# Reordering the start-up and the hand-over from attention to the expert layer in a fused attention and mixture-of-experts kernel with hand-written semaphores

A Trainium2 kernel in raw Bass, reviewed for correctness before it was run.

## The reference

~~~python
import numpy as np
import jax
import jax.numpy as jnp
def _softmax(x, axis=-1):
    return jax.nn.softmax(x, axis=axis)
def _gelu(x):
    return jax.nn.gelu(x, approximate=True)
def _silu(x):
    return jax.nn.silu(x)
def _sigmoid(x):
    return jax.nn.sigmoid(x)
def _layernorm(x, axis=-1, eps=1e-05):
    m = jnp.mean(x, axis=axis, keepdims=True)
    v = jnp.var(x, axis=axis, keepdims=True)
    return (x - m) / jnp.sqrt(v + eps)
def _scatter_add(tgt, idx, src, axis=0):
    return tgt.at[idx].add(src)
def _segment_sum(src, seg, n):
    return jax.ops.segment_sum(src, seg, n)
kernel_name = 'mk_flamingo_gated_d1_seqx_r8_0f1e99'
def setup_inputs(seed: int=0):
    np.random.seed(seed)
    _w = jnp.asarray
    def _rec_inputs():
        import jax
        import jax.numpy as jnp
        _rk = jax.random.key(seed)
        x = -0.0002928 + 1 * jax.random.normal(jax.random.fold_in(_rk, 1), (16, 128, 128), jnp.float32)
        _lenS = 128 - jax.random.randint(jax.random.fold_in(_rk, 7), (16,), 0, max(1, 128 // 4) + 1, jnp.int32)
        _lenS2 = 128 - jax.random.randint(jax.random.fold_in(_rk, 8), (16,), 0, max(1, 128 // 4) + 1, jnp.int32)
        _ctx_1024P = jax.random.normal(jax.random.fold_in(_rk, 11), (16, 16, 128), jnp.float32)
        _ctx_1024c = jax.random.dirichlet(jax.random.fold_in(_rk, 511), 0.3 * jnp.ones((16,), jnp.float32), (16, 128))
        _ctx_1024t = jnp.einsum('bsk,bkd->bsd', _ctx_1024c, _ctx_1024P)
        _ctx_1024t = _ctx_1024t * jax.lax.rsqrt(jnp.mean(jnp.square(_ctx_1024t)) + 1e-12) * 0.953939
        ctx_1024 = -1.39393e-06 + 0.999914 * (_ctx_1024t + 0.3 * jax.random.normal(jax.random.fold_in(_rk, 611), (16, 128, 128), jnp.float32))
        _validS = jnp.arange(128)[None, :] < _lenS[:, None]
        _validS2 = jnp.arange(128)[None, :] < _lenS2[:, None]
        _causal = jnp.tril(jnp.ones((128, 128), dtype=bool))
        mask_SxS2_bk0 = jnp.logical_not(jnp.broadcast_to(_validS2[0:1, :], (128, 128)))
        _g = jax.random.normal(jax.random.fold_in(_rk, 9001), (2, 1), jnp.float32)
        _g = jnp.sign(_g) * jnp.maximum(jnp.abs(_g), 1.0) + (_g == 0) * 1.0
        g_xattn = _g[0]
        g_ffn = _g[1]
        return (x, ctx_1024, mask_SxS2_bk0, g_xattn, g_ffn)
    x, ctx_1024, mask_SxS2_bk0, g_xattn, g_ffn = _rec_inputs()
    def _L0_xattn_setup():
        import jax, jax.numpy as jnp
        import numpy as np
        D_MODEL = 128
        N_HEADS = 16
        D_HEAD = D_MODEL // N_HEADS
        B, S = (2, 256)
        key = jax.random.key(seed)
        ks = jax.random.split(key, 7)
        query = jax.random.normal(ks[0], (B, S, D_MODEL), dtype=jnp.float32)
        k_in = jax.random.normal(ks[1], (B, S, D_MODEL), dtype=jnp.float32)
        v_in = jax.random.normal(ks[2], (B, S, D_MODEL), dtype=jnp.float32)
        mask = jnp.tril(jnp.ones((S, S), dtype=bool))
        scale = 1.0 / np.sqrt(D_MODEL)
        Wq = jax.random.normal(ks[3], (D_MODEL, D_MODEL), dtype=jnp.float32) * scale
        Wk = jax.random.normal(ks[4], (D_MODEL, D_MODEL), dtype=jnp.float32) * scale
        Wv = jax.random.normal(ks[5], (D_MODEL, D_MODEL), dtype=jnp.float32) * scale
        Wo = jax.random.normal(ks[6], (D_MODEL, D_MODEL), dtype=jnp.float32) * scale
        return {'query': query, 'key': k_in, 'value': v_in, 'mask': mask, 'Wq': Wq, 'Wk': Wk, 'Wv': Wv, 'Wo': Wo}
    _L0_xattn_all = _L0_xattn_setup()
    _L0_xattn_in = {k: v for k, v in _L0_xattn_all.items() if k in ('Wq', 'Wk', 'Wv', 'Wo')}
    del _L0_xattn_all
    def _L0_ffn_setup():
        import jax, jax.numpy as jnp
        import numpy as np
        B, S, H, E, K = (2, 128, 128, 8, 2)
        F = 4 * H
        key = jax.random.key(seed)
        ks = jax.random.split(key, 8)
        std = 0.02
        return {'x': jax.random.normal(ks[0], (B, S, H), jnp.float32), 'gate_w': jax.random.normal(ks[1], (E, H), jnp.float32) * (std / np.sqrt(H)), 'gate_bias': jnp.zeros((E,), jnp.float32), 'Wu': jax.random.normal(ks[2], (E, F, H), jnp.float32) * std, 'bu': jnp.zeros((E, F), jnp.float32), 'Wd': jax.random.normal(ks[3], (E, H, F), jnp.float32) * std, 'bd': jnp.zeros((E, H), jnp.float32), 'sWu': jax.random.normal(ks[4], (F, H), jnp.float32) * std, 'sbu': jnp.zeros((F,), jnp.float32), 'sWd': jax.random.normal(ks[5], (H, F), jnp.float32) * std, 'sbd': jnp.zeros((H,), jnp.float32)}
    _L0_ffn_all = _L0_ffn_setup()
    _L0_ffn_in = {k: v for k, v in _L0_ffn_all.items() if k in ('gate_w', 'gate_bias', 'Wu', 'bu', 'Wd', 'bd', 'sWu', 'sbu', 'sWd', 'sbd')}
    del _L0_ffn_all
    return {'x': x, 'ctx_1024': ctx_1024, 'mask_SxS2_bk0': mask_SxS2_bk0, 'g_xattn': g_xattn, 'g_ffn': g_ffn, 'L0_xattn_Wq': _L0_xattn_in['Wq'], 'L0_xattn_Wk': _L0_xattn_in['Wk'], 'L0_xattn_Wv': _L0_xattn_in['Wv'], 'L0_xattn_Wo': _L0_xattn_in['Wo'], 'L0_ffn_gate_w': _L0_ffn_in['gate_w'], 'L0_ffn_gate_bias': _L0_ffn_in['gate_bias'], 'L0_ffn_Wu': _L0_ffn_in['Wu'], 'L0_ffn_bu': _L0_ffn_in['bu'], 'L0_ffn_Wd': _L0_ffn_in['Wd'], 'L0_ffn_bd': _L0_ffn_in['bd'], 'L0_ffn_sWu': _L0_ffn_in['sWu'], 'L0_ffn_sbu': _L0_ffn_in['sbu'], 'L0_ffn_sWd': _L0_ffn_in['sWd'], 'L0_ffn_sbd': _L0_ffn_in['sbd']}
def reference(x, ctx_1024, mask_SxS2_bk0, g_xattn, g_ffn, L0_xattn_Wq, L0_xattn_Wk, L0_xattn_Wv, L0_xattn_Wo, L0_ffn_gate_w, L0_ffn_gate_bias, L0_ffn_Wu, L0_ffn_bu, L0_ffn_Wd, L0_ffn_bd, L0_ffn_sWu, L0_ffn_sbu, L0_ffn_sWd, L0_ffn_sbd):
    import jax
    import jax.numpy as jnp
    def _L0_xattn_ref(query, key, value, mask, Wq, Wk, Wv, Wo):
        import jax, jax.numpy as jnp
        import numpy as np
        D_MODEL = 128
        N_HEADS = 16
        D_HEAD = D_MODEL // N_HEADS
        B, S = (2, 256)
        b, sq, d = query.shape
        q = (query @ Wq.T).reshape(b, sq, N_HEADS, D_HEAD).transpose(0, 2, 1, 3)
        k = (key @ Wk.T).reshape(b, -1, N_HEADS, D_HEAD).transpose(0, 2, 1, 3)
        v = (value @ Wv.T).reshape(b, -1, N_HEADS, D_HEAD).transpose(0, 2, 1, 3)
        scores = jnp.einsum('bhqd,bhkd->bhqk', q, k) / jnp.sqrt(jnp.float32(D_HEAD))
        scores = jnp.where(mask[None, None, :, :], scores, jnp.float32(-1000000000.0))
        attn = jax.nn.softmax(scores, axis=-1)
        ctx = jnp.einsum('bhqk,bhkd->bhqd', attn, v)
        ctx = ctx.transpose(0, 2, 1, 3).reshape(b, sq, d)
        return ctx @ Wo.T
    def _L0_ffn_ref(x, gate_w, gate_bias, Wu, bu, Wd, bd, sWu, sbu, sWd, sbd):
        import jax, jax.numpy as jnp
        import numpy as np
        B, S, H, E, K = (2, 128, 128, 8, 2)
        F = 4 * H
        b, s, h = x.shape
        x_flat = x.reshape(-1, h)
        T = x_flat.shape[0]
        scores = jax.nn.sigmoid(x_flat @ gate_w.T + gate_bias)
        top_scores, top_idx = jax.lax.top_k(scores, K)
        top_scores = top_scores / (top_scores.sum(-1, keepdims=True) + 1e-06)
        w = jnp.zeros((T, E), x.dtype).at[jnp.arange(T)[:, None], top_idx].add(top_scores)
        h1 = jnp.einsum('th,efh->etf', x_flat, Wu) + bu[:, None, :]
        a1 = jax.nn.gelu(h1, approximate=False)
        y = jnp.einsum('etf,ehf->eth', a1, Wd) + bd[:, None, :]
        combined = jnp.einsum('te,eth->th', w, y)
        sh = jax.nn.gelu(x_flat @ sWu.T + sbu, approximate=False)
        shared = (sh @ sWd.T + sbd) * 0.1
        return (combined + shared).reshape(b, s, h)
    x = x + jnp.tanh(g_xattn[0]) * _L0_xattn_ref(_layernorm(x, axis=-1), ctx_1024, ctx_1024, mask_SxS2_bk0, L0_xattn_Wq, L0_xattn_Wk, L0_xattn_Wv, L0_xattn_Wo)
    x = x + jnp.tanh(g_ffn[0]) * _L0_ffn_ref(_layernorm(x, axis=-1), L0_ffn_gate_w, L0_ffn_gate_bias, L0_ffn_Wu, L0_ffn_bu, L0_ffn_Wd, L0_ffn_bd, L0_ffn_sWu, L0_ffn_sbu, L0_ffn_sWd, L0_ffn_sbd)
    return x
_drawn_inputs = setup_inputs
def setup_inputs(seed=0):
    import zlib
    import numpy as np
    out = dict(_drawn_inputs(seed))
    spreads = {'L0_ffn_gate_bias': (0.0, 0.1),
     'L0_ffn_bu': (0.0, 0.551),
     'L0_ffn_bd': (0.0, 0.1),
     'L0_ffn_sbu': (0.0, 0.8),
     'L0_ffn_sbd': (0.0, 0.8)}
    factors = {'L0_ffn_sWu': 8.0, 'L0_ffn_sWd': 8.0}
    for name, (base, spread) in spreads.items():
        noise = np.random.default_rng([zlib.crc32(name.encode()), seed]).standard_normal(out[name].shape)
        drawn = base * np.exp(spread * noise) if base else spread * noise
        out[name] = jnp.asarray(drawn.astype(out[name].dtype))
    for name, factor in factors.items():
        out[name] = (out[name] * factor).astype(out[name].dtype)
    return out
~~~

## The kernel before

This version passed the check below.

Parts that the change does not touch are left out, as marked.

~~~python
from contextlib import ExitStack
import concourse.bass as bass
import concourse.mybir as mybir
import numpy as np
def build(nc, x_in, ctxT_in, mask_in, g_x_in, g_f_in, wqkvo_in, wffn_in, bu_in, bd_in, gate_wT_in, gate_b_in,
          ident_in, earlier_in, out_dram):
    f32, f32r, bf16, fp16, u8 = (mybir.dt.float32, mybir.dt.float32r, mybir.dt.bfloat16, mybir.dt.float16,
                                 mybir.dt.uint8)
    ALU, ACT, AX = mybir.AluOpType, mybir.ActivationFunctionType, mybir.AxisListType
    NB, SEQ, D = x_in.shape
    HEADS, DH = 16, D // 16
    E1 = wffn_in.shape[1] // 2
    E = E1 - 1
    GB = 4
    NG = NB // GB
    TOK = GB * SEQ
    HU = 4
    UB = HEADS // HU
    UN = GB * UB
    PARTS = ((0, 0), (1, 0), (0, 1))
    KR = len(PARTS) * HU * DH
    VC = 3 * DH + 1
    FC = wffn_in.shape[2] // D
    CH = E1 * FC
    EPS, MASKED, TINY = 1e-5, 1e9, 1e-6
    QSCALE = float(1.0 / np.sqrt(np.float32(DH)))
    SHARED_WEIGHT = 0.1
    qk_dram = nc.dram_tensor("qk_dram", (4, D, NB * SEQ), f32, kind="Internal").ap()
    w_dram = nc.dram_tensor("w_dram", (NG, E, TOK), f32, kind="Internal").ap()
    ctx = ExitStack()
    with ctx:
        def sb(name, shape, dt):
            return ctx.enter_context(nc.sbuf_tensor(name, shape, dt))
        def sem(name):
            return ctx.enter_context(nc.semaphore(name))
        bank = [ctx.enter_context(nc.psum_tensor(f"bank{i}", [128, 512], f32)) for i in range(8)]
# ... lines 37 to 97 left out
        sig = sb("sig", [128, GB, E], f32)
        compare = wqkvo[:, :].rearrange("p (a t e f) -> p a t e f", a=2, t=GB, e=E)
        beats, ties = compare[:, 0], compare[:, 1]
        rank = sb("rank", [128, GB, E], f32)
        sig_top = sb("sig_top", [128, GB, E], f32)
        top_sum = sb("top_sum", [128, GB], f32)
        inv_top = sb("inv_top", [128, GB], f32)
        weight = sb("weight", [128, GB, E1], f32)
        weightT = sb("weightT", [E1, TOK], f32)
        act = ctxT[:, :].rearrange("p (s n) -> p s n", s=4)
        moe = w_raw[:, 1, :]
        result = w_raw[:, 0, :].rearrange("p (b d) -> p b d", b=GB)
        s_mask, s_ident, s_small, s_wa, s_x0, s_xrest = sem("mask_in"), sem("ident_in"), sem("small_in"), sem("wa_in"), sem("x0_in"), sem("xrest_in")
        s_wraw = [sem("wraw_even"), sem("wraw_odd")]
        s_k_out, s_q_out = sem("k_out"), sem("q_out")
        s_qpack = [sem("q_pack_even"), sem("q_pack_odd")]
        s_kpack, s_kpack_first = [sem("k_pack_even"), sem("k_pack_odd")], sem("k_pack_first")
        s_wt_out, s_wall, s_out = sem("weightT_out"), sem("weight_all_in"), sem("out")
        s_pool0, s_mk, s_wah, s_wal, s_tanh, s_ib = (sem("pool_constants"), sem("mask_done"), sem("wa_hi"), sem("wa_lo"),
                                                    sem("tanh_done"), sem("identb_done"))
        s_kzero = sem("k_pack_zero")
        s_wh, s_wl = sem("ffn_w_hi"), sem("ffn_w_lo")
        s_mv, s_ve, s_pw, s_rs = sem("mean_var_p"), sem("var_eps_p"), sem("pow_p"), sem("inv_std_p")
        s_xn, s_xT, s_xh, s_xl = sem("xn_p"), sem("xnT_psum"), sem("xnT_hi"), sem("xnT_lo")
        s_ch, s_cl, s_q, s_k, s_v = sem("cT_hi"), sem("cT_lo"), sem("q_psum"), sem("k_psum"), sem("v_psum")
        s_qh, s_ql, s_kh, s_kl = sem("q_hi"), sem("q_lo"), sem("k_hi"), sem("k_lo")
        s_vh, s_vr, s_vm, s_vl = sem("v_high"), sem("v_rest"), sem("v_mid"), sem("v_low")
        s_s, s_mx, s_ex, s_t, s_ph, s_pl, s_pv = (sem("scores"), sem("neg_max"), sem("exps"), sem("probT"),
                                                  sem("probT_hi"), sem("probT_lo"), sem("pv"))
        s_os, s_on, s_oT, s_oh, s_ol, s_o, s_x2 = (sem("o_sum"), sem("o_norm"), sem("oT"), sem("oT_hi"), sem("oT_lo"),
                                                   sem("wo_out"), sem("residual"))
        s_mv2, s_ve2, s_rs2, s_xn2, s_xT2 = (sem("mean_var_f"), sem("var_eps_f"), sem("inv_std_f"),
                                                    sem("xn_f"), sem("xnT_f"))
        s_fh, s_fl, s_fh2, s_fl2 = sem("ffnT_hi_tile"), sem("ffnT_lo_tile"), sem("ffnT_hi"), sem("ffnT_lo")
# ... lines 132 to 150 left out
        def load_k_part(engine, j, h, c, loaded):
            for n in range(HU):
                src = qk_dram[2 + PARTS[c][1], :, bass.ds(j * TOK + h * 2 * SEQ, 2 * SEQ)].rearrange(
                    "(g n d) t -> n d g t", g=UB, n=HU)[n]
                p = DH * (HU * c + n)
                engine.dma_start(k_pack[p:p + DH, h, :, n, :].bitcast(f32), src).then_inc(loaded, 16)
        block = ctx.enter_context(nc.Block())
        @block.sync
        def _(sp):
            xv = x_in.rearrange("b p d -> p b d")
            sp.dma_start(x[:, 0:GB, :], xv[:, 0:GB, :]).then_inc(s_x0, 16)
            sp.dma_start(ctxT[:, 0:TOK], ctxT_in[:, 0:TOK]).then_inc(s_x0, 16)
            sp.dma_start(wqkvo[:, :], wqkvo_in).then_inc(s_wa, 16)
            sp.dma_start(identf[:, :], ident_in).then_inc(s_ident, 16)
            sp.dma_start(mask8[:, :], mask_in).then_inc(s_mask, 16)
            sp.dma_start(gates[:, 0:1], g_x_in.partition_broadcast(128)).then_inc(s_small, 16)
            sp.dma_start(gates[:, 1:2], g_f_in.partition_broadcast(128)).then_inc(s_small, 16)
            sp.dma_start(earlier[:, :], earlier_in.partition_broadcast(128)).then_inc(s_small, 16)
            sp.dma_start(gate_b[:, :], gate_b_in.partition_broadcast(128)).then_inc(s_small, 16)
            sp.dma_start(gate_w[:, :], gate_wT_in).then_inc(s_small, 16)
            sp.dma_start(bu[:, :], bu_in).then_inc(s_small, 16)
            sp.dma_start(bd[:, :], bd_in).then_inc(s_small, 16)
            sp.dma_start(x[:, GB:NB, :], xv[:, GB:NB, :]).then_inc(s_xrest, 16)
            sp.dma_start(ctxT[:, TOK:NB * SEQ], ctxT_in[:, TOK:NB * SEQ]).then_inc(s_xrest, 16)
            def store_k(j):
                sp.wait_ge(s_kl, j + 1)
                sp.dma_start(qk_dram[2:4, :, at(j, TOK)].rearrange("a r t -> r a t"),
                             k_parts.bitcast(f32)).then_inc(s_k_out, 16)
            def store_q(j):
                sp.wait_ge(s_ql, j + 1)
                for part, tile in ((1, q_lo), (0, q_hi)):
                    sp.dma_start(qk_dram[part, :, at(j, TOK)], tile.bitcast(f32)).then_inc(s_q_out, 16)
            def load_k(j, h):
                for c in range(len(PARTS)):
# ... lines 185 to 214 left out
            def weights_round(j):
                sp.wait_ge(s_wTs, j + 1)
                sp.dma_start(w_dram[bass.ds(j, 1), :, :].rearrange("a e t -> (a e) t"),
                             weightT[1:E1, :]).then_inc(s_wt_out, 16)
# ... lines 219 to 232 left out
        def _(pool):
# ... lines 234 to 241 left out
            pool.wait_ge(s_pool0, 5)
            pool.wait_ge(s_mk, 1)
            def context_low(j):
                pool.wait_ge(s_ch, j + 1)
                g.tensor_tensor(cT_lo, ctxT[:, at(j, TOK)], cT_hi.bitcast(f32), ALU.subtract).then_inc(s_cl, 1)
            def norm_scale(j):
                pool.wait_ge(s_ve, j + 1)
                g.tensor_tensor(inv_std[:, :], var_eps[:, :], minus_half[:, :], ALU.pow).then_inc(s_pw, 1)
                pool.wait_ge(s_pw, j + 1)
                g.tensor_tensor(inv_std_open[:, :], inv_std[:, :], row_open[:, 0:1].broadcast_to([128, GB]),
                                ALU.mult).then_inc(s_rs, 1)
            def rows(a, n=TOK // DH):
                return a.rearrange("p (n d) -> p n d", n=n)
            def v_rounds(j):
                mid = v_parts[:, at(j, GB), :, DH:2 * DH].rearrange("p b h d -> p (b h) d")
                low = v_parts[:, at(j, GB), :, 2 * DH:3 * DH].rearrange("p b h d -> p (b h) d")
                pool.wait_ge(s_vr, j + 1)
                g.tensor_tensor(mid, rows(wqkvo[:, :]), rows(ones[:, :]), ALU.mult).then_inc(s_vm, 1)
                pool.wait_ge(s_vm, j + 1)
                g.tensor_tensor(low, rows(wqkvo[:, :]), mid, ALU.subtract).then_inc(s_vl, 1)
            def load_w(n, k):
                g.dma_start(w_raw[:, k:k + 1, :], wffn_in[:, bass.ds(n, 1), :]).then_inc(s_wraw[k], 16)
            def split_w(n, k, uses):
                pool.wait_ge(s_wraw[k], 16 * uses)
                hi, lo = w_hi[:, bass.ds(n, 1), :], w_lo[:, bass.ds(n, 1), :]
                g.tensor_tensor(hi, w_raw[:, k:k + 1, :], ones[:, :].rearrange("p (a n) -> p a n", a=1),
                                ALU.mult).then_inc(s_wh, 1)
                pool.wait_ge(s_wh, n + 1)
                g.tensor_tensor(lo, w_raw[:, k:k + 1, :], hi.bitcast(f32), ALU.subtract).then_inc(s_wl, 1)
            per_group = 2 * E1 // (NG - 1)
            def split_beside(k, last):
                for m in range(per_group):
                    n = k * per_group + m
                    split_w(n, m % 2, k * (per_group // 2) + m // 2 + 1)
                    if not (last and m >= per_group - 2):
                        pool.wait_ge(s_wl, n + 1)
                        load_w(n + 2, m % 2)
            context_low(0)
            norm_scale(0)
            g.memset(k_pack[:, 1, :, :, :].bitcast(f32), 0.0).then_inc(s_kzero, 1)
            pool.wait_ge(s_k_out, 16)
            load_k_part(pool, 0, 0, len(PARTS) - 1, s_kpack_first)
            v_rounds(0)
            for k in range(2):
                load_w(k, k)
            with pool.Fori(0, NG - 2) as k:
                context_low(k + 1)
                norm_scale(k + 1)
                split_beside(k, False)
                v_rounds(k + 1)
            context_low(NG - 1)
            norm_scale(NG - 1)
            split_beside(NG - 2, True)
            v_rounds(NG - 1)
# ... lines 296 to 315 left out
            inverse_std(0)
            exp_gate(0)
            stage_f(0, True)
            with pool.Fori(1, NG - 1) as i:
                stage_f(i, True)
            stage_f(NG - 1, False)
        @block.scalar
        def _(act_e):
            a = nc.scalar
            act_e.wait_ge(s_wa, 16)
            a.activation(wqkvo_hi[:, :], wqkvo[:, :], ACT.Copy).then_inc(s_wah, 1)
            def context_high(j):
                if not isinstance(j, int) or j:
                    act_e.wait_ge(s_xrest, 32)
                else:
                    act_e.wait_ge(s_x0, 32)
                wait(act_e, s_v, j)
                a.activation(cT_hi, ctxT[:, at(j, TOK)], ACT.Copy).then_inc(s_ch, 1)
            def k_high(j, bk):
                act_e.wait_ge(s_k, j + 1)
                wait(act_e, s_k_out, 16 * j)
                a.activation(k_hi, bk[:, :], ACT.Copy).then_inc(s_kh, 1)
            def xn_high(j, bk):
                act_e.wait_ge(s_xT, j + 1)
                a.activation(xnT_hi[:, :], bk[:, :], ACT.Copy).then_inc(s_xh, 1)
            def v_high(j, bk):
                act_e.wait_ge(s_v, j + 1)
                a.activation(v_parts[:, at(j, GB), :, 0:DH],
                             bk[:, :].rearrange("p (b h d) -> p b h d", b=GB, h=HEADS), ACT.Copy).then_inc(s_vh, 1)
            def q_high(j, bk):
                act_e.wait_ge(s_q, j + 1)
                wait(act_e, s_q_out, 32 * j)
                a.activation(q_hi, bk[:, :], ACT.Copy, scale=QSCALE).then_inc(s_qh, 1)
            context_high(0)
            k_high(0, bank[2])
            xn_high(0, bank[0])
            q_high(0, bank[1])
            v_high(0, bank[3])
            act_e.wait_ge(s_small, 16 * 7)
            a.activation(tanh_gates[:, :], gates[:, :], ACT.Tanh).then_inc(s_tanh, 1)
            a.activation(gate_hi[:, :], gate_w[:, :], ACT.Copy).then_inc(s_tanh, 1)
            def exps(n, u):
                act_e.wait_ge(s_mx, n + 1)
                wait(act_e, s_t, n - 1)
# ... lines 360 to 363 left out
            def step(i, u, more):
# ... lines 365 to 368 left out
                wait(act_e, s_pv, n - 1)
                a.activation(probT_hi[:, u % 2, :], bank[4 + u % 2][:, :], ACT.Copy).then_inc(s_ph, 1)
                if u % UB == 2:
                    high_o(GB * i + u // UB - 1, (u // UB - 1) % 2)
# ... lines 373 to 375 left out
                    if u == 1:
                        k_high(i + 1, bank[7])
                    if u == 4:
                        xn_high(i + 1, bank[7])
                    if u == 5:
                        q_high(i + 1, bank[7])
                    if u == 8:
                        v_high(i + 1, bank[7])
                else:
                    if u == 8:
                        tile_high(0, bank[7])
                    if u == 10:
                        keep_parts(0)
            def high_o(b, par):
                if isinstance(b, int) and b < 0:
                    return
                act_e.wait_ge(s_oT, b + 1)
                wait(act_e, s_o, b - 1)
                a.activation(oT_hi[:, par, :], bank[7][:, 0:SEQ], ACT.Copy).then_inc(s_oh, 1)
            def tile_high(j, bk):
                act_e.wait_ge(s_xT2, j + 1)
                wait(act_e, s_gz, j)
                a.activation(xnT_hi[:, :], bk[:, :], ACT.Copy).then_inc(s_fh, 1)
            def keep_parts(j):
                act_e.wait_ge(s_fh, j + 1)
                a.activation(ffnT_hi[:, at(j, TOK)], xnT_hi[:, :].bitcast(f32), ACT.Copy).then_inc(s_fh2, 1)
                act_e.wait_ge(s_fl, j + 1)
                a.activation(ffnT_lo[:, at(j, TOK)], xnT_lo[:, :].bitcast(f32), ACT.Copy).then_inc(s_fl2, 1)
            def weight_rows(j):
                act_e.wait_ge(s_wT, j + 1)
                wait(act_e, s_wt_out, 16 * j)
                wait(act_e, s_bdp, j)
                a.activation(weightT[:, :], bank[7][0:E1, :], ACT.Copy).then_inc(s_wTs, 1)
            exps(0, 0)
            for_groups(act_e, step, UN)
            weight_rows(0)
            high_o(NB - 1, 1)
            def bias_term(i):
                act_e.wait_ge(s_bdp, i + 1)
                wait(act_e, s_first, i)
                a.activation(bias_sum, bank[6][:, :], ACT.Copy).then_inc(s_bds, 1)
            def ffn_step(i, n, more):
                m = CH * i + n
                act_e.wait_ge(s_u, m + 1)
                wait(act_e, s_al, m - 3)
# ... lines 421 to 431 left out
                if more and n == 31:
                    weight_rows(i + 1)
            def high_act(m, n):
                act_e.wait_ge(s_ge, m + 1)
                wait(act_e, s_down_of(m), m - 3)
                a.activation(act_hi[:, n % 4, :], act[:, n % 4, :], ACT.Copy).then_inc(s_ah, 1)
            def s_down_of(m):
                return s_y
            for_groups(act_e, ffn_step, CH)
        @block.vector
        def _(dve):
            v = nc.vector
            dve.wait_ge(s_mask, 16)
            v.tensor_copy(maskf[:, :], mask8[:, :]).then_inc(s_ib, 1)
            dve.wait_ge(s_ib, 1)
            v.reduce_max(row_open[:, :], maskf[:, :], AX.X).then_inc(s_mk, 1)
            v.tensor_scalar(mask_low[:, :], maskf[:, :], 1.0, MASKED, ALU.subtract, ALU.mult).then_inc(s_ib, 1)
            dve.wait_ge(s_mk, 1)
            dve.wait_ge(s_ib, 2)
            v.tensor_scalar(mask_bias[:, :], mask_low[:, :], row_open[:, 0:1], None, ALU.mult).then_inc(s_mk, 1)
            def token_tile(i, t):
                return x[:, at(i * GB + t, 1), :].rearrange("p a d -> p (a d)")
            def norm_stats(i, tiles):
                for t in tiles:
                    v.bn_stats(stats[:, t, :], token_tile(i, t))
            def norm_mean(i, smv, sve):
                dve.drain()
                for t in range(GB):
                    v.bn_aggr(mean_var[:, t, :], stats[:, t, :]).then_inc(smv, 1)
                dve.wait_ge(smv, GB * i + GB)
                v.tensor_scalar(var_eps[:, :], mean_var[:, :, 1], EPS, None, ALU.add).then_inc(sve, 1)
            def norm_apply(i, scale, sxn, tiles):
                for t in tiles:
                    v.tensor_scalar(xn[:, t, :], token_tile(i, t), mean_var[:, t, 0:1], scale[:, t:t + 1],
                                    ALU.subtract, ALU.mult).then_inc(sxn, 1)
            def apply_p(j, tiles):
                dve.wait_ge(s_rs, j + 1)
                wait(dve, s_xT, j)
                norm_apply(j, inv_std_open, s_xn, tiles)
            def k_low(j, bk):
                dve.wait_ge(s_kh, j + 1)
                v.tensor_tensor(k_lo, bk[:, :], k_hi.bitcast(f32), ALU.subtract).then_inc(s_kl, 1)
            def xn_low(j, bk):
                dve.wait_ge(s_xh, j + 1)
                v.tensor_tensor(xnT_lo[:, :], bk[:, :], xnT_hi[:, :].bitcast(f32), ALU.subtract).then_inc(s_xl, 1)
            def v_low(j, bk):
                dve.wait_ge(s_vh, j + 1)
                wait(dve, s_vl, j)
                v.tensor_tensor(v_rest[:, :, :, :].rearrange("p b h d -> p (b h) d"),
                                bk[:, :].rearrange("p (n d) -> p n d", d=DH),
                                v_parts[:, at(j, GB), :, 0:DH].rearrange("p b h d -> p (b h) d"),
                                ALU.subtract).then_inc(s_vr, 1)
            def q_low(j, bk):
                dve.wait_ge(s_qh, j + 1)
                v.scalar_tensor_tensor(q_lo, bk[:, :], QSCALE, q_hi.bitcast(f32), ALU.mult,
                                       ALU.subtract).then_inc(s_ql, 1)
            dve.wait_ge(s_x0, 32)
            norm_stats(0, range(GB))
            norm_mean(0, s_mv, s_ve)
            dve.wait_ge(s_wah, 1)
            v.tensor_tensor(wqkvo_lo[:, :], wqkvo[:, :], wqkvo_hi[:, :].bitcast(f32), ALU.subtract).then_inc(s_wal, 1)
            dve.wait_ge(s_ident, 16)
            v.tensor_copy(identb[:, :], identf[:, :]).then_inc(s_ib, 1)
            k_low(0, bank[2])
            apply_p(0, range(GB))
            xn_low(0, bank[0])
            q_low(0, bank[1])
            dve.wait_ge(s_wal, 1)
            v_low(0, bank[3])
            dve.wait_ge(s_xrest, 32)
            dve.wait_ge(s_tanh, 2)
            v.tensor_tensor(gate_lo[:, :], gate_w[:, :], gate_hi[:, :].bitcast(f32), ALU.subtract).then_inc(s_wal, 1)
            def maxima(n, u):
                dve.wait_ge(s_s, n + 1)
                v.tensor_reduce(neg_max[:, u % 4, :], bank[u % 4][:, :].rearrange("p (j k) -> p j k", j=HU), AX.X,
                                ALU.max, negate=True).then_inc(s_mx, 1)
            def normalize(b, par):
# ... lines 509 to 511 left out
                o = bank[6][:, 0:HEADS * VC].rearrange("p (h c) -> p h c", c=VC)
                v.tensor_reduce(o_sum[:, :, :], o[:, :, 0:3 * DH].rearrange("p h (c d) -> p h d c", c=3), AX.X,
                                ALU.add).then_inc(s_os, 1)
                v.reciprocal(inv_sum[:, :], o[:, :, VC - 1]).then_inc(s_os, 1)
                dve.wait_ge(s_os, 2 * b + 2)
                v.tensor_tensor(o_norm[:, par, :, :], o_sum[:, :, :],
                                inv_sum[:, :].rearrange("p (h a) -> p h a", a=1).broadcast_to([128, HEADS, DH]),
                                ALU.mult).then_inc(s_on, 1)
            def low_o(b, par):
                if isinstance(b, int) and b < 0:
                    return
                dve.wait_ge(s_oh, b + 1)
                v.tensor_tensor(oT_lo[:, par, :], bank[7][:, 0:SEQ], oT_hi[:, par, :].bitcast(f32),
                                ALU.subtract).then_inc(s_ol, 1)
            def residual(b, par):
                if isinstance(b, int) and b < 0:
# ... lines 528 to 530 left out
                v.scalar_tensor_tensor(xb, bank[7][:, SEQ:SEQ + D], tanh_gates[:, 0:1], xb, ALU.mult,
                                       ALU.add).then_inc(s_x2, 1)
            def step(i, u, more):
                if u + 2 < UN or more:
# ... lines 535 to 537 left out
                v.tensor_tensor(probT_lo[:, u % 2, :], bank[4 + u % 2][:, :], probT_hi[:, u % 2, :],
                                ALU.subtract).then_inc(s_pl, 1)
                b, par = GB * i + u // UB - 1, (u // UB - 1) % 2
                if u % UB == 0:
# ... lines 542 to 546 left out
                if more:
# ... lines 548 to 552 left out
                    if u == 2:
                        apply_p(i + 1, (0, 1))
                    if u == 3:
                        apply_p(i + 1, (2, 3))
                    if u == 4:
                        xn_low(i + 1, bank[7])
                    if u == 5:
                        q_low(i + 1, bank[7])
                    if u == 8:
                        v_low(i + 1, bank[7])
                else:
                    if u == 1:
                        norm_stats(0, range(GB))
                    if u == 3:
                        norm_mean(0, s_mv2, s_ve2)
                    if u == 5:
                        dve.wait_ge(s_rs2, 1)
                        norm_apply(0, inv_std, s_xn2, range(GB))
                    if u == 8:
                        xn_parts(0, bank[7])
                    if u == 9:
                        gate_logits(0)
                    if 11 <= u < 16:
                        route(0, u - 11)
            def xn_parts(j, bk):
                dve.wait_ge(s_fh, j + 1)
                v.tensor_tensor(xnT_lo[:, :], bk[:, :], xnT_hi[:, :].bitcast(f32), ALU.subtract).then_inc(s_fl, 1)
            def gate_logits(j):
                dve.wait_ge(s_gz, j + 1)
                v.scalar_tensor_tensor(neg_z[:, :, :], bank[7][:, 0:GB * E].rearrange("p (t e) -> p t e", t=GB), -1.0,
                                       gate_b[:, :].rearrange("p (a e) -> p a e", a=1).broadcast_to([128, GB, E]),
                                       ALU.mult, ALU.subtract).then_inc(s_nz, 1)
            def route(j, part):
                steps = 9
                if part == 0:
                    dve.wait_ge(s_ez, j + 1)
                    v.tensor_scalar(sig_den[:, :, :], exp_neg_z[:, :, :], 1.0, None, ALU.add).then_inc(s_rt, 1)
                    dve.wait_ge(s_rt, steps * j + 1)
                    v.reciprocal(sig[:, :, :], sig_den[:, :, :]).then_inc(s_rt, 1)
                if part == 1:
# ... lines 593 to 599 left out
                    before = earlier[:, :].rearrange("p (a n) -> p a n", a=1).broadcast_to([128, GB, E * E])
                    v.tensor_tensor(flat, flat, before, ALU.mult).then_inc(s_rt, 1)
                if part == 2:
                    dve.wait_ge(s_rt, steps * j + 5)
                    v.tensor_tensor(beats[:, :, :, :], beats[:, :, :, :], ties[:, :, :, :], ALU.add).then_inc(s_rt, 1)
                    dve.wait_ge(s_rt, steps * j + 6)
                    v.tensor_reduce(rank[:, :, :], beats[:, :, :, :], AX.X, ALU.add).then_inc(s_rt, 1)
                if part == 3:
                    dve.wait_ge(s_rt, steps * j + 7)
                    v.scalar_tensor_tensor(sig_top[:, :, :], rank[:, :, :], 2.0, sig[:, :, :], ALU.is_lt,
                                           ALU.mult).then_inc(s_rt, 1)
                    dve.wait_ge(s_rt, steps * j + 8)
                    v.tensor_reduce(top_sum[:, :], sig_top[:, :, :], AX.X, ALU.add).then_inc(s_rt, 1)
                    dve.wait_ge(s_rt, steps * j + 9)
                    v.tensor_scalar(top_sum[:, :], top_sum[:, :], TINY, None, ALU.add).then_inc(s_w, 1)
                if part == 4:
                    dve.wait_ge(s_w, 3 * j + 1)
# ... lines 617 to 619 left out
                    v.tensor_tensor(weight[:, :, 1:E1], sig_top[:, :, :],
                                    inv_top[:, :].rearrange("p (t a) -> p t a", a=1).broadcast_to([128, GB, E]),
                                    ALU.mult).then_inc(s_w, 1)
            maxima(0, 0)
            maxima(1, 1)
# ... lines 625 to 628 left out
            def combine(i, e):
# ... lines 630 to 636 left out
                else:
                    dve.wait_ge(s_wall, 16 * (E * i + E))
                    wait(dve, s_add, E * i + e - 2)
                    v.tensor_tensor(y_scaled[:, e % 2, :], y[:, :], weight_all[:, e - 1, :], ALU.mult).then_inc(s_ys, 1)
            def finish(i):
                if isinstance(i, int) and i < 0:
# ... lines 643 to 645 left out
                v.scalar_tensor_tensor(result[:, :, :], bank[7][:, :].rearrange("p (b d) -> p b d", b=GB),
                                       tanh_gates[:, 1:2], x[:, at(i, GB), :], ALU.mult, ALU.add).then_inc(s_res, 1)
            def ffn_step(i, n, more):
                m = CH * i + n
                dve.wait_ge(s_ah, m + 1)
                wait(dve, s_y, m - 3)
                v.tensor_tensor(act_lo[:, n % 4, :], act[:, n % 4, :], act_hi[:, n % 4, :].bitcast(f32),
                                ALU.subtract).then_inc(s_al, 1)
                if n == 8:
                    combine(i, 0)
# ... lines 656 to 681 left out
        def _(pe):
# ... lines 683 to 687 left out
            def wa(part, k):
                return part[:, D * k:D * (k + 1)]
            pe.wait_ge(s_ident, 16)
            pe.wait_ge(s_wah, 1)
            def project_k(j, bk):
                pe.wait_ge(s_cl, j + 1)
                three(bk[:, :], wa(wqkvo_hi, 1), wa(wqkvo_lo, 1), cT_hi, cT_lo).then_inc(s_k, 1)
            def transpose_xn(j, bk):
                pe.wait_ge(s_xn, GB * j + GB)
# ... lines 697 to 699 left out
            def project_v(j, bk):
                for t in range(GB):
                    c = slice(SEQ * t, SEQ * (t + 1))
                    last = three(bk[:, c], cT_hi[:, c], cT_lo[:, c], wa(wqkvo_hi, 2), wa(wqkvo_lo, 2))
                last.then_inc(s_v, 1)
            def project_q(j, bk):
                pe.wait_ge(s_xl, j + 1)
                three(bk[:, :], wa(wqkvo_hi, 0), wa(wqkvo_lo, 0), xnT_hi[:, :], xnT_lo[:, :]).then_inc(s_q, 1)
            pe.wait_ge(s_wal, 1)
            project_k(0, bank[2])
            transpose_xn(0, bank[0])
            project_v(0, bank[3])
            project_q(0, bank[1])
            def scores(i, u):
                b, g = u // UB, u % UB
                h = b // 2
                if u % (UN // 2) == 0:
                    pe.wait_ge(s_qpack[h], 16 * len(PARTS) * (i + 1))
                    pe.wait_ge(s_kpack[h], 16 * HU * (len(PARTS) * (i + 1) - (1 if h == 0 else 0)))
                out = bank[u % 4]
                t = slice(SEQ * (b % 2), SEQ * (b % 2 + 1))
                out4 = out[:, :].rearrange("p (j k) -> p j k", j=HU)
                mm(out4, q_pack[:, h, g, t], k_pack[0:KR, h, g, :, t], start=True, stop=False)
                mm(out4, identb[:, :],
                   mask_bias[:, :].rearrange("p (a k) -> p a k", a=1).broadcast_to([128, HU, SEQ]),
                   start=False, stop=True).then_inc(s_s, 1)
            def pv(i, u):
# ... lines 727 to 740 left out
            def o_transpose(b, par):
                if isinstance(b, int) and b < 0:
                    return
                pe.wait_ge(s_on, b + 1)
                wait(pe, s_x2, b)
                nc.tensor.transpose(bank[7][:, 0:SEQ], o_norm[:, par, :, :].rearrange("p h d -> p (h d)"),
                                    identf[:, :]).then_inc(s_oT, 1)
# ... lines 748 to 759 left out
            def gate(j):
# ... lines 761 to 765 left out
                last.then_inc(s_gz, 1)
            def weight_transpose(j):
                pe.wait_ge(s_w, 3 * j + 3)
                for t in range(GB):
                    last = nc.tensor.transpose(bank[7][0:E1, SEQ * t:SEQ * (t + 1)], weight[:, t, :], identf[:, :])
                last.then_inc(s_wT, 1)
            def step(i, u, more):
# ... lines 773 to 783 left out
                last.then_inc(s_t, 1)
                b, par = GB * i + u // UB - 1, (u // UB - 1) % 2
                if u % UB == 2:
                    if more and u == 2:
                        pe.wait_ge(s_kl, i + 2)
                    if more and u == 6:
                        pe.wait_ge(s_ql, i + 2)
                    if more and u == 10:
                        pe.wait_ge(s_vr, i + 2)
                    if not more and u == 10:
                        pe.wait_ge(s_nz, 1)
                    o_transpose(b, par)
                if u:
                    pv(i, u - 1)
                elif not (isinstance(i, int) and i == 0):
                    pv(i - 1, UN - 1)
                if u % UB == 3:
                    wo(b, par)
                if more:
                    if u == 1:
                        wait(pe, s_x2, b)
                        project_k(i + 1, bank[7])
                    if u == 4:
                        wait(pe, s_x2, b)
                        transpose_xn(i + 1, bank[7])
                    if u == 5:
                        project_q(i + 1, bank[7])
                    if u == 8:
                        wait(pe, s_x2, b)
                        project_v(i + 1, bank[7])
                else:
                    if u == 8:
                        wait(pe, s_x2, b)
                        ffn_transpose(0, bank[7])
                    if u == 9:
                        pe.wait_ge(s_wal, 2)
                        gate(0)
            pe.wait_ge(s_mk, 2)
            pe.wait_ge(s_ib, 3)
            pe.wait_ge(s_vl, 1)
            pe.wait_ge(s_kl, 1)
            pe.wait_ge(s_ql, 1)
            pe.wait_ge(s_pool0, 5)
            pe.wait_ge(s_kpack_first, 16 * HU)
            for u in range(3):
                scores(0, u)
            for_groups(pe, step, UN)
            def bias_term(i):
                pe.wait_ge(s_wTs, i + 1)
                pe.wait_ge(s_fh2, i + 1)
                mm(bank[6][:, :], bd[:, :], weightT[:, :], start=True, stop=True).then_inc(s_bdp, 1)
            def up(i, n):
# ... lines 836 to 841 left out
                three(bank[n % 4][:, :], w_hi[:, e, k], w_lo[:, e, k], ffnT_hi[:, at(i, TOK)],
                      ffnT_lo[:, at(i, TOK)]).then_inc(s_u, 1)
            def down(i, n):
                m = CH * i + n
# ... lines 846 to 854 left out
            def moe_transpose(i):
                if isinstance(i, int) and i < 0:
                    return
                pe.wait_ge(s_add, E * i + E)
                pe.wait_ge(s_wTs, min(NG, i + 2) if isinstance(i, int) else i + 2)
                for t in range(GB):
                    last = nc.tensor.transpose(bank[7][:, D * t:D * (t + 1)], moe[:, SEQ * t:SEQ * (t + 1)], identf[:, :])
                last.then_inc(s_moeT, 1)
            def ffn_step(i, n, more):
# ... lines 864 to 873 left out
                    gate(i + 1)
                if more and n == 28:
                    weight_transpose(i + 1)
                if n == 0:
                    bias_term(i)
            pv(NG - 1, UN - 1)
            pe.wait_ge(s_wl, 2 * E1)
            pe.wait_ge(s_ex, NG * UN)
            pe.wait_ge(s_x2, NB - 1)
            weight_transpose(0)
            for n in range(2):
                up(0, n)
            pe.wait_ge(s_wTs, 1)
            up(0, 2)
            o_transpose(NB - 1, 1)
            wo(NB - 1, 1)
            pe.wait_ge(s_x2, NB)
            for_groups(pe, ffn_step, CH)
            moe_transpose(NG - 1)
def kernel(x, ctx_1024, mask_SxS2_bk0, g_xattn, g_ffn, L0_xattn_Wq, L0_xattn_Wk, L0_xattn_Wv, L0_xattn_Wo,
           L0_ffn_gate_w, L0_ffn_gate_bias, L0_ffn_Wu, L0_ffn_bu, L0_ffn_Wd, L0_ffn_bd, L0_ffn_sWu, L0_ffn_sbu,
           L0_ffn_sWd, L0_ffn_sbd):
# ... lines 896 to 900 left out
    NB, SEQ, D = x.shape
    E, F = host(L0_ffn_bu).shape
    ctxT = host(host(ctx_1024).reshape(NB * SEQ, D).T)
    wqkvo = host(np.stack([host(w).T for w in (L0_xattn_Wq, L0_xattn_Wk, L0_xattn_Wv, L0_xattn_Wo)], 1).reshape(D, 4 * D))
    wu = np.concatenate([host(L0_ffn_sWu)[None], host(L0_ffn_Wu)], 0)
    wd = np.concatenate([host(L0_ffn_sWd)[None], host(L0_ffn_Wd)], 0)
# ... lines 907 to 919 left out
    args = [nc.dram_tensor(n, a.shape, mybir.dt.from_np(a.dtype), kind="ExternalInput").ap() for n, a in arrays.items()]
    out = nc.dram_tensor("out", (NB, SEQ, D), mybir.dt.float32, kind="ExternalOutput").ap()
# ... lines 922 to 925 left out
~~~

## The change

The change shortens two serial stretches of the kernel. At the start, the first activations and the first context block get separate semaphores, the first layer norm runs ahead of the mask work, and the first query projection runs ahead of the value projection. In the last attention group, the norm, transpose, gate and routing for the first expert-layer group move to earlier steps. The routing-weight transpose and its evacuation now happen inside that group instead of after it, so the expert matmuls can begin sooner.

~~~diff
--- before.py
+++ after.py
@@ -106,9 +106,9 @@
         weightT = sb("weightT", [E1, TOK], f32)
         act = ctxT[:, :].rearrange("p (s n) -> p s n", s=4)
         moe = w_raw[:, 1, :]
         result = w_raw[:, 0, :].rearrange("p (b d) -> p b d", b=GB)
-        s_mask, s_ident, s_small, s_wa, s_x0, s_xrest = sem("mask_in"), sem("ident_in"), sem("small_in"), sem("wa_in"), sem("x0_in"), sem("xrest_in")
+        s_mask, s_ident, s_small, s_wa, s_x0, s_c0, s_xrest = sem("mask_in"), sem("ident_in"), sem("small_in"), sem("wa_in"), sem("x0_in"), sem("ctx0_in"), sem("xrest_in")
         s_wraw = [sem("wraw_even"), sem("wraw_odd")]
         s_k_out, s_q_out = sem("k_out"), sem("q_out")
         s_qpack = [sem("q_pack_even"), sem("q_pack_odd")]
         s_kpack, s_kpack_first = [sem("k_pack_even"), sem("k_pack_odd")], sem("k_pack_first")
@@ -158,9 +158,9 @@
         @block.sync
         def _(sp):
             xv = x_in.rearrange("b p d -> p b d")
             sp.dma_start(x[:, 0:GB, :], xv[:, 0:GB, :]).then_inc(s_x0, 16)
-            sp.dma_start(ctxT[:, 0:TOK], ctxT_in[:, 0:TOK]).then_inc(s_x0, 16)
+            sp.dma_start(ctxT[:, 0:TOK], ctxT_in[:, 0:TOK]).then_inc(s_c0, 16)
             sp.dma_start(wqkvo[:, :], wqkvo_in).then_inc(s_wa, 16)
             sp.dma_start(identf[:, :], ident_in).then_inc(s_ident, 16)
             sp.dma_start(mask8[:, :], mask_in).then_inc(s_mask, 16)
             sp.dma_start(gates[:, 0:1], g_x_in.partition_broadcast(128)).then_inc(s_small, 16)
@@ -275,10 +275,10 @@
                     split_w(n, m % 2, k * (per_group // 2) + m // 2 + 1)
                     if not (last and m >= per_group - 2):
                         pool.wait_ge(s_wl, n + 1)
                         load_w(n + 2, m % 2)
+            norm_scale(0)
             context_low(0)
-            norm_scale(0)
             g.memset(k_pack[:, 1, :, :, :].bitcast(f32), 0.0).then_inc(s_kzero, 1)
             pool.wait_ge(s_k_out, 16)
             load_k_part(pool, 0, 0, len(PARTS) - 1, s_kpack_first)
             v_rounds(0)
@@ -321,15 +321,13 @@
             stage_f(NG - 1, False)
         @block.scalar
         def _(act_e):
             a = nc.scalar
-            act_e.wait_ge(s_wa, 16)
-            a.activation(wqkvo_hi[:, :], wqkvo[:, :], ACT.Copy).then_inc(s_wah, 1)
             def context_high(j):
                 if not isinstance(j, int) or j:
                     act_e.wait_ge(s_xrest, 32)
                 else:
-                    act_e.wait_ge(s_x0, 32)
+                    act_e.wait_ge(s_c0, 16)
                 wait(act_e, s_v, j)
                 a.activation(cT_hi, ctxT[:, at(j, TOK)], ACT.Copy).then_inc(s_ch, 1)
             def k_high(j, bk):
                 act_e.wait_ge(s_k, j + 1)
@@ -346,8 +344,10 @@
                 act_e.wait_ge(s_q, j + 1)
                 wait(act_e, s_q_out, 32 * j)
                 a.activation(q_hi, bk[:, :], ACT.Copy, scale=QSCALE).then_inc(s_qh, 1)
             context_high(0)
+            act_e.wait_ge(s_wa, 16)
+            a.activation(wqkvo_hi[:, :], wqkvo[:, :], ACT.Copy).then_inc(s_wah, 1)
             k_high(0, bank[2])
             xn_high(0, bank[0])
             q_high(0, bank[1])
             v_high(0, bank[3])
@@ -381,12 +381,14 @@
                         q_high(i + 1, bank[7])
                     if u == 8:
                         v_high(i + 1, bank[7])
                 else:
-                    if u == 8:
+                    if u == 4:
                         tile_high(0, bank[7])
-                    if u == 10:
+                    if u == 7:
                         keep_parts(0)
+                    if u == 13:
+                        weight_rows(0)
             def high_o(b, par):
                 if isinstance(b, int) and b < 0:
                     return
                 act_e.wait_ge(s_oT, b + 1)
@@ -407,9 +409,8 @@
                 wait(act_e, s_bdp, j)
                 a.activation(weightT[:, :], bank[7][0:E1, :], ACT.Copy).then_inc(s_wTs, 1)
             exps(0, 0)
             for_groups(act_e, step, UN)
-            weight_rows(0)
             high_o(NB - 1, 1)
             def bias_term(i):
                 act_e.wait_ge(s_bdp, i + 1)
                 wait(act_e, s_first, i)
@@ -440,16 +441,8 @@
             for_groups(act_e, ffn_step, CH)
         @block.vector
         def _(dve):
             v = nc.vector
-            dve.wait_ge(s_mask, 16)
-            v.tensor_copy(maskf[:, :], mask8[:, :]).then_inc(s_ib, 1)
-            dve.wait_ge(s_ib, 1)
-            v.reduce_max(row_open[:, :], maskf[:, :], AX.X).then_inc(s_mk, 1)
-            v.tensor_scalar(mask_low[:, :], maskf[:, :], 1.0, MASKED, ALU.subtract, ALU.mult).then_inc(s_ib, 1)
-            dve.wait_ge(s_mk, 1)
-            dve.wait_ge(s_ib, 2)
-            v.tensor_scalar(mask_bias[:, :], mask_low[:, :], row_open[:, 0:1], None, ALU.mult).then_inc(s_mk, 1)
             def token_tile(i, t):
                 return x[:, at(i * GB + t, 1), :].rearrange("p a d -> p (a d)")
             def norm_stats(i, tiles):
                 for t in tiles:
@@ -484,17 +477,25 @@
             def q_low(j, bk):
                 dve.wait_ge(s_qh, j + 1)
                 v.scalar_tensor_tensor(q_lo, bk[:, :], QSCALE, q_hi.bitcast(f32), ALU.mult,
                                        ALU.subtract).then_inc(s_ql, 1)
-            dve.wait_ge(s_x0, 32)
+            dve.wait_ge(s_x0, 16)
             norm_stats(0, range(GB))
             norm_mean(0, s_mv, s_ve)
+            dve.wait_ge(s_mask, 16)
+            v.tensor_copy(maskf[:, :], mask8[:, :]).then_inc(s_ib, 1)
+            dve.wait_ge(s_ib, 1)
+            v.reduce_max(row_open[:, :], maskf[:, :], AX.X).then_inc(s_mk, 1)
+            v.tensor_scalar(mask_low[:, :], maskf[:, :], 1.0, MASKED, ALU.subtract, ALU.mult).then_inc(s_ib, 1)
+            dve.wait_ge(s_mk, 1)
+            dve.wait_ge(s_ib, 2)
+            v.tensor_scalar(mask_bias[:, :], mask_low[:, :], row_open[:, 0:1], None, ALU.mult).then_inc(s_mk, 1)
             dve.wait_ge(s_wah, 1)
             v.tensor_tensor(wqkvo_lo[:, :], wqkvo[:, :], wqkvo_hi[:, :].bitcast(f32), ALU.subtract).then_inc(s_wal, 1)
             dve.wait_ge(s_ident, 16)
             v.tensor_copy(identb[:, :], identf[:, :]).then_inc(s_ib, 1)
+            apply_p(0, range(GB))
             k_low(0, bank[2])
-            apply_p(0, range(GB))
             xn_low(0, bank[0])
             q_low(0, bank[1])
             dve.wait_ge(s_wal, 1)
             v_low(0, bank[3])
@@ -560,21 +561,22 @@
                         q_low(i + 1, bank[7])
                     if u == 8:
                         v_low(i + 1, bank[7])
                 else:
-                    if u == 1:
+                    if u == 0:
                         norm_stats(0, range(GB))
-                    if u == 3:
                         norm_mean(0, s_mv2, s_ve2)
-                    if u == 5:
+                    if u == 2:
                         dve.wait_ge(s_rs2, 1)
                         norm_apply(0, inv_std, s_xn2, range(GB))
-                    if u == 8:
+                    if u == 4:
                         xn_parts(0, bank[7])
+                    if u == 5:
+                        gate_logits(0)
                     if u == 9:
-                        gate_logits(0)
-                    if 11 <= u < 16:
-                        route(0, u - 11)
+                        route(0, 0)
+                    if 9 <= u < 13:
+                        route(0, u - 8)
             def xn_parts(j, bk):
                 dve.wait_ge(s_fh, j + 1)
                 v.tensor_tensor(xnT_lo[:, :], bk[:, :], xnT_hi[:, :].bitcast(f32), ALU.subtract).then_inc(s_fl, 1)
             def gate_logits(j):
@@ -707,10 +709,10 @@
                 three(bk[:, :], wa(wqkvo_hi, 0), wa(wqkvo_lo, 0), xnT_hi[:, :], xnT_lo[:, :]).then_inc(s_q, 1)
             pe.wait_ge(s_wal, 1)
             project_k(0, bank[2])
             transpose_xn(0, bank[0])
+            project_q(0, bank[1])
             project_v(0, bank[3])
-            project_q(0, bank[1])
             def scores(i, u):
                 b, g = u // UB, u % UB
                 h = b // 2
                 if u % (UN // 2) == 0:
@@ -789,10 +791,12 @@
                     if more and u == 6:
                         pe.wait_ge(s_ql, i + 2)
                     if more and u == 10:
                         pe.wait_ge(s_vr, i + 2)
-                    if not more and u == 10:
+                    if not more and u == 6:
                         pe.wait_ge(s_nz, 1)
+                    if not more and u == 14:
+                        pe.wait_ge(s_wTs, 1)
                     o_transpose(b, par)
                 if u:
                     pv(i, u - 1)
                 elif not (isinstance(i, int) and i == 0):
@@ -811,14 +815,17 @@
                     if u == 8:
                         wait(pe, s_x2, b)
                         project_v(i + 1, bank[7])
                 else:
-                    if u == 8:
+                    if u == 4:
                         wait(pe, s_x2, b)
                         ffn_transpose(0, bank[7])
-                    if u == 9:
+                    if u == 5:
                         pe.wait_ge(s_wal, 2)
                         gate(0)
+                    if u == 13:
+                        wait(pe, s_x2, b)
+                        weight_transpose(0)
             pe.wait_ge(s_mk, 2)
             pe.wait_ge(s_ib, 3)
             pe.wait_ge(s_vl, 1)
             pe.wait_ge(s_kl, 1)
@@ -879,12 +886,10 @@
             pv(NG - 1, UN - 1)
             pe.wait_ge(s_wl, 2 * E1)
             pe.wait_ge(s_ex, NG * UN)
             pe.wait_ge(s_x2, NB - 1)
-            weight_transpose(0)
             for n in range(2):
                 up(0, n)
-            pe.wait_ge(s_wTs, 1)
             up(0, 2)
             o_transpose(NB - 1, 1)
             wo(NB - 1, 1)
             pe.wait_ge(s_x2, NB)
~~~

## The check

The check is the build for the chip, then a run in the instruction-level simulator with its race detector on. The run must end, and the outputs must be finite and agree with the reference within bounds. The ways it can end:

A. it passes
B. a data race: two accesses to the same memory (SBUF, PSUM or DRAM) that nothing orders, a PSUM bank conflict among them
C. a semaphore race: a wait that different increments can meet, or an increment or clear that is not ordered with a wait and can change what the wait sees
D. deadlock or hang: instructions wait on each other for ever, whether the build finds the cycle, the simulator stops, or the run times out
E. NaN or inf turns up in an output or on the way
F. wrong values: finite, but they differ from the reference by more than the check allows
G. a read of memory that was never written or still holds another tile's data, or an access out of bounds
H. the build refuses the kernel: no space, an operand or instruction that the hardware rules do not allow, or a check of the builder such as low-precision accumulation
I. the chip stops the program with an error

## The review, before the run

The constants are NB=16, GB=4, NG=4, UB=4 and UN=16, so the last group is i=3 with batches 12 to 15.

**Split load semaphore.** `s_x0` and `s_c0` each receive one DMA of 16.
- DVE waits `s_x0, 16` and reads only x.
- ACT waits `s_c0, 16` before `context_high(0)`.
- Pool reads ctxT in `context_low(0)` behind `s_ch`, so it is ordered through ACT.
- An old wait of 32 on `s_x0` in an unshown line would hang. None is visible.

**Start-up cycles.**
- DVE runs stats, mean, mask, `wqkvo_lo`, `identb`, `apply_p`, `k_low`, `xn_low`, `q_low`, `v_low`.
- Pool needs `s_mk` 1 and `s_ve` 1 for `norm_scale(0)`. DVE issues both before it waits on `s_rs`.
- PE order is now k, xn transpose, q, v. ACT evacuates k, xn, q, v, and DVE follows the same order.
- cT_hi and cT_lo stay live until `project_v(0)`. `context_high(1)` waits `s_v` 1, so the swap is safe.
- `v_low(0)` overwrites wqkvo (v_rest) behind `s_wah` and `s_wal`.
- The `s_ib` counts 1, 2, 3 and the `s_mk` counts 1, 2 keep their order.

**Bank 7 at u=4 to 6.**
- `wo(11)` writes at u=3 and the residual of batch 11 reads it.
- At u=4, b is 12, so `wait(pe, s_x2, b)` requires batches 0 to 11 to be finished before `ffn_transpose(0)`.
- ACT `tile_high` and then DVE `xn_parts` read the bank, chained by `s_fh`.
- `gate(0)` at u=5 needs xnT_lo, so it must follow `s_fl`; its own wait is not shown and is unchanged.
- PE waits `s_nz` at u=6 before `o_transpose(12)`; that wait moved from u=10 together with the gate.
- This matches the slots that `transpose_xn` and `project_q` use in earlier groups.

**Bank 7 at u=13 to 14.**
- b is 14, so PE waits for the residual of batch 13, the last user of the bank (`wo(13)` at u=11).
- `weight_transpose(0)` waits `s_w` 3. DVE supplies it at u=12, because `route(0, u - 8)` runs parts 1 to 4 at u=9 to 12 and part 0 runs first at u=9.
- ACT `weight_rows(0)` at u=13 waits `s_wT`.
- PE waits `s_wTs, 1` at u=14 before `o_transpose(14)` writes the bank again. The wait removed after the loop is therefore still covered.

**Deadlock in the last group.**
- PE step 13 needs DVE step 12. DVE step 12 needs probT_hi of u=12, which ACT writes from PE's transposes of u=12, and `pv(11)` and scores 14; PE has issued those transposes, `pv(11)` and the scores by its step 12.
- ACT writes probT_hi for u=13 before `weight_rows(0)`, so DVE step 13 is not blocked by it.
- DVE at u=2 waits `s_rs2`. Pool reaches `inverse_std(0)` after `v_rounds(3)`, whose `s_vr` came in group 2.
- DVE at u=9 waits `s_ez`, which Pool produces from the `s_nz` of u=5.

**Reused SBUF.**
- Stats, mean_var, var_eps and xn were last used for group 3's attention norm, in group 2. DVE has since waited `s_rs` 4 and `s_xh` 4.
- x of group 0 has been final since group 1.
- `beats` and `ties` alias wqkvo, which is also v_rest. PE's `pv` of group 3 must already follow `v_rounds(3)`, and DVE has normalized batch 12 at u=4, before the first write at u=9.
- `keep_parts(0)` at u=7 follows `s_fh` and `s_fl`. Any q, k or cT staging that might share ffnT was drained before group 3's scores.

**Least trusted place.** `s_wTs` 1 now fires near u=13, so SP can write weightT to w_dram and begin the weight_all loads while attention still runs.
- weight_all takes 16 KiB per partition, and its allocation is not shown.
- If it shares k_pack, the last reader is `scores(3, 15)`. Scores appear to run three steps ahead (three are primed), so it issues at PE step 12, before `weight_transpose(0)` in PE order, and that is safe.
- Exps, probT and v_parts are still live then, but by size they look too small to hold weight_all.

**Numerics and build.** The arithmetic, shapes and dtypes are unchanged. One more semaphore stays well inside 256.

Chances: A 89%, B 4%, C 1%, D 3%, E 0.5%, F 1%, G 0.5%, H 0.5%, I 0.5%.

Forecast: A.

## The result

The version passed the check.

## Which parts matter

Each of these was run through the same check:

- the change without its part at lines 279 to 331 (from `context_low(0)`) of the kernel before: deadlocked ("DeadlockException: Deadlock detected! / simulate(): machine quiescent with 63 timeline(s) still parked — deadlock: /   core 0 I-2095: parked on SemWait { wait: SyncWait { sync_type: semaphore, id: 131, ant_name: Some("inv_std_p"), wait_mode: sem_ge_imm, wait_value: Some(1), wait_reg: None }, receive_overhead_ns: 7 }")
- the change without its part at lines 444 to 491 (from `dve.wait_ge(s_mask, 16)`) of the kernel before: deadlocked ("DeadlockException: Deadlock detected! / simulate(): machine quiescent with 25 timeline(s) still parked — deadlock: /   core 0 I-2077: parked on SemWait { wait: SyncWait { sync_type: semaphore, id: 104, ant_name: Some("x0_in"), wait_mode: sem_ge_imm, wait_value: Some(32), wait_reg: None }, receive_overhead_ns: 7 }")

## Why

The version passed with the race detector on. The runs with a part left out bear on the split of `s_x0`. For the moves in the last attention group, only the pass itself speaks.

**The split of `s_x0`.** After the change SP increments `s_x0` once, by 16, for x, and `s_c0` once, by 16, for the first context block. Three places must agree: the DMA lines, ACT's `act_e.wait_ge(s_c0, 16)` and DVE's `dve.wait_ge(s_x0, 16)`.
- Without the DVE part, DVE keeps `dve.wait_ge(s_x0, 32)` ahead of `norm_stats(0, range(GB))`. The run stops with a wait on "x0_in" for 32, and only 16 ever arrives.
- Without the Pool and ACT part, the printed wait is on "inv_std_p" for 1, which is DVE's `dve.wait_ge(s_rs, j + 1)` in `apply_p(0)`. Its holder is Pool's `norm_scale(0)`, which in that run stands after `context_low(0)`. That call waits for `s_ch`, and ACT raises `s_ch` only behind `act_e.wait_ge(s_x0, 32)`.
- In both runs the cause is a target that no increment can reach. The run without the Pool and ACT part prints a victim on DVE, two engines from the wait on ACT that is the cause. Neither run isolates the Pool swap.

**The new start order.** Pool waits `pool.wait_ge(s_mk, 1)` before `norm_scale(0)`. DVE issues the `reduce_max` that raises `s_mk`, and before it `norm_mean(0, s_mv, s_ve)`, ahead of `apply_p(0)`. With the mask block placed after `apply_p(0)`, DVE would wait for Pool and Pool for DVE (not run). Running `project_q(0)` before `project_v(0)` keeps cT_hi in use longer. `wait(act_e, s_v, j)` in `context_high(1)` guards the overwrite.

**Bank 7 in the last group (i=3).**
- At u=4, b is 12, so `wait(pe, s_x2, b)` holds `ffn_transpose(0)` until batches 0 to 11 are finished.
- `gate(0)` writes at u=5. `pe.wait_ge(s_nz, 1)` now stands at u=6, before `o_transpose(12)`. Left at u=10, the transpose could have overwritten logits that DVE was still reading (not run).
- At u=13, b is 14, so PE waits for the residual of batch 13 before `weight_transpose(0)`. `pe.wait_ge(s_wTs, 1)` at u=14 holds `o_transpose(14)` until ACT's `weight_rows(0)` has read the bank. Dropping it would leave that read against the PE write (not run).

**Routing before its consumer.** `route(0, 0)` and `route(0, 1)` run at u=9, and parts 2 to 4 at u=10 to 12. `s_w` therefore has its count before DVE's step 13, while PE waits for 3 at u=13. With the old range `11 <= u < 16`, part 4 would run in DVE's step 15. That step needs probabilities PE transposes in its own step 15, after the parked wait at 13, so a hang would follow (not run).

**Merged norm steps.** `norm_stats` and `norm_mean` now share u=0. `dve.drain()` at the head of `norm_mean` separates them, as it already did at start-up.

**Not settled.** No run tests the last-group moves one by one. The argument for wqkvo, which `beats` and `ties` share, and for the earlier `weight_all` load rests partly on lines that are left out. The runs also show no time saved.

## On a chip

No run on a chip is shown, and no timing, so nothing shown says whether the shorter serial stretches are a gain there. By the Trainium skill's page "PSUM — Partial Sum Buffer", two engines in one bank and quadrant at once raise an error on the chip, so bank 7's closer hand-overs rest on semaphores, those named above among them.

## The review in hindsight

The forecast was right. The first step that decided it was following the split semaphore to each visible consumer: ACT on `s_c0`, DVE on `s_x0`, each at 16. The review said that an old wait of 32 on `s_x0` would hang, and both runs with a part left out hung for that reason.

The second was counting the last group with real numbers. It used b=12 at u=4, b=14 at u=13, and routing parts 1 to 4 at u=9 to 12, so the two moved transposes into bank 7 had a named wait before them. For `gate(0)` it noted that the wait on `s_fl` is not shown.

Its least trusted place, the earlier store of weightT and load of `weight_all`, was rightly marked as open because the allocation is not shown. The pass shows no fault there in the simulator, without confirming the guess about what it shares. The review did not mention that `norm_stats` and `norm_mean` now meet in one step with only `dve.drain()` between them. That is a small gap, without effect on the forecast.

## What to carry to other kernels

When one semaphore is split in two, list every wait on the old one, and settle for each which of the two loads it needs (or both) and with which target. Both runs that left a 32 behind against a single increment of 16 stopped for ever. The printed wait may be a victim, so walk from it back through the engines to the first wait that no increment can satisfy. When work on a shared PSUM bank moves to an earlier step, check that the wait guarding the next write to that bank moves with it.
